# Redistribution of the quantisation steps of the feed-forward part among GpSimd, ScalarE and VectorE

A Trainium2 kernel in raw Bass, reviewed for correctness before it was run.

## The reference

~~~python
import numpy as np
import jax
import jax.numpy as jnp
def _softmax(x, axis=-1):
    return jax.nn.softmax(x, axis=axis)
def _gelu(x):
    return jax.nn.gelu(x, approximate=True)
def _silu(x):
    return jax.nn.silu(x)
def _sigmoid(x):
    return jax.nn.sigmoid(x)
def _layernorm(x, axis=-1, eps=1e-05):
    m = jnp.mean(x, axis=axis, keepdims=True)
    v = jnp.var(x, axis=axis, keepdims=True)
    return (x - m) / jnp.sqrt(v + eps)
def _scatter_add(tgt, idx, src, axis=0):
    return tgt.at[idx].add(src)
def _segment_sum(src, seg, n):
    return jax.ops.segment_sum(src, seg, n)
kernel_name = 'mk_audio_tower_d1_tok_audfeat1024_r4_caaf2e'
def setup_inputs(seed: int=0):
    np.random.seed(seed)
    _w = jnp.asarray
    def _rec_inputs():
        import jax
        import jax.numpy as jnp
        _rk = jax.random.key(seed)
        x = -0.000154596 + 0.999967 * jax.random.normal(jax.random.fold_in(_rk, 1), (64, 256, 64), jnp.float32)
        return x
    x = _rec_inputs()
    def _L0_tok_setup():
        import jax, jax.numpy as jnp
        import numpy as np
        BS, NX, CN = (32, 4096, 64)
        key = jax.random.key(seed)
        k1, k2 = jax.random.split(key)
        x = jax.random.normal(k1, (BS, NX, CN), dtype=jnp.float32)
        haar_ker = jax.random.normal(k2, (4, 4), dtype=jnp.float32)
        return {'x': x, 'haar_ker': haar_ker}
    _L0_tok_all = _L0_tok_setup()
    _L0_tok_in = {k: v for k, v in _L0_tok_all.items() if k in ('haar_ker',)}
    del _L0_tok_all
    def _L0_attn_setup():
        import math
        import jax, jax.numpy as jnp
        import numpy as np
        EMBED_DIM = 256
        NUM_HEADS = 16
        HEAD_DIM = EMBED_DIM // NUM_HEADS
        def _xavier(key, fan_in, fan_out):
            lim = math.sqrt(6.0 / (fan_in + fan_out))
            return jax.random.uniform(key, (fan_out, fan_in), jnp.float32, -lim, lim)
        key = jax.random.key(seed)
        kx, kq, kk, kv, ko = jax.random.split(key, 5)
        B, L = (4, 512)
        x = jax.random.normal(kx, (B, L, EMBED_DIM), jnp.float32)
        return {'x': x, 'wq': _xavier(kq, EMBED_DIM, EMBED_DIM), 'bq': jnp.zeros((EMBED_DIM,), jnp.float32), 'wk': _xavier(kk, EMBED_DIM, EMBED_DIM), 'bk': jnp.zeros((EMBED_DIM,), jnp.float32), 'wv': _xavier(kv, EMBED_DIM, EMBED_DIM), 'bv': jnp.zeros((EMBED_DIM,), jnp.float32), 'wo': _xavier(ko, EMBED_DIM, EMBED_DIM), 'bo': jnp.zeros((EMBED_DIM,), jnp.float32)}
    _L0_attn_all = _L0_attn_setup()
    _L0_attn_in = {k: v for k, v in _L0_attn_all.items() if k in ('wq', 'bq', 'wk', 'bk', 'wv', 'bv', 'wo', 'bo')}
    del _L0_attn_all
    def _L0_ffn_setup():
        import jax, jax.numpy as jnp
        import numpy as np
        BLOCK = 32
        W_BITS = 4
        ACT_BITS = 16
        def act_qdq(x):
            qmax = 2.0 ** (ACT_BITS - 1) - 1.0
            scale = jnp.maximum(jnp.max(jnp.abs(x)) / qmax, 1e-12)
            return jnp.clip(jnp.round(x / scale), -qmax - 1.0, qmax) * scale
        def fixed_qdq_u16(x):
            scale = 1.0 / 65536.0
            return jnp.clip(jnp.round(x / scale), 0.0, 65535.0) * scale
        def lpbq_dequant(w):
            O, I = w.shape
            qmax = 2.0 ** (W_BITS - 1) - 1.0
            wb = w.reshape(O, I // BLOCK, BLOCK)
            s = jnp.maximum(jnp.max(jnp.abs(wb), axis=-1, keepdims=True) / qmax, 1e-12)
            wq = jnp.clip(jnp.round(wb / s), -qmax - 1.0, qmax) * s
            return wq.reshape(O, I)
        key = jax.random.key(seed)
        k1, k2, k3, k4 = jax.random.split(key, 4)
        B, S, H, I = (2, 1024, 256, 768)
        x = jax.random.normal(k1, (B, S, H), jnp.float32)
        w_gate = jax.random.normal(k2, (I, H), jnp.float32) * 0.02
        w_up = jax.random.normal(k3, (I, H), jnp.float32) * 0.02
        w_down = jax.random.normal(k4, (H, I), jnp.float32) * 0.02
        return {'x': x, 'w_gate': w_gate, 'w_up': w_up, 'w_down': w_down}
    _L0_ffn_all = _L0_ffn_setup()
    _L0_ffn_in = {k: v for k, v in _L0_ffn_all.items() if k in ('w_gate', 'w_up', 'w_down')}
    del _L0_ffn_all
    return {'x': x, 'L0_tok_haar_ker': _L0_tok_in['haar_ker'], 'L0_attn_wq': _L0_attn_in['wq'], 'L0_attn_bq': _L0_attn_in['bq'], 'L0_attn_wk': _L0_attn_in['wk'], 'L0_attn_bk': _L0_attn_in['bk'], 'L0_attn_wv': _L0_attn_in['wv'], 'L0_attn_bv': _L0_attn_in['bv'], 'L0_attn_wo': _L0_attn_in['wo'], 'L0_attn_bo': _L0_attn_in['bo'], 'L0_ffn_w_gate': _L0_ffn_in['w_gate'], 'L0_ffn_w_up': _L0_ffn_in['w_up'], 'L0_ffn_w_down': _L0_ffn_in['w_down']}
def reference(x, L0_tok_haar_ker, L0_attn_wq, L0_attn_bq, L0_attn_wk, L0_attn_bk, L0_attn_wv, L0_attn_bv, L0_attn_wo, L0_attn_bo, L0_ffn_w_gate, L0_ffn_w_up, L0_ffn_w_down):
    import jax
    import jax.numpy as jnp
    def _L0_tok_ref(x, haar_ker):
        import jax, jax.numpy as jnp
        import numpy as np
        BS, NX, CN = (32, 4096, 64)
        bs, nx, cn = x.shape
        cl = nx // 4
        xb = jnp.transpose(x, (0, 2, 1)).reshape(bs, cn, cl, 4)
        r = jnp.einsum('bclj,kj->blkc', xb, haar_ker)
        return r.reshape(bs, cl, 4 * cn)
    def _L0_attn_ref(x, wq, bq, wk, bk, wv, bv, wo, bo):
        import math
        import jax, jax.numpy as jnp
        import numpy as np
        EMBED_DIM = 256
        NUM_HEADS = 16
        HEAD_DIM = EMBED_DIM // NUM_HEADS
        def _xavier(key, fan_in, fan_out):
            lim = math.sqrt(6.0 / (fan_in + fan_out))
            return jax.random.uniform(key, (fan_out, fan_in), jnp.float32, -lim, lim)
        B, L, D = x.shape
        H, Dh = (NUM_HEADS, HEAD_DIM)
        def proj(w, b):
            return (jnp.einsum('bld,ed->ble', x, w) + b).reshape(B, L, H, Dh).transpose(0, 2, 1, 3)
        q, k, v = (proj(wq, bq), proj(wk, bk), proj(wv, bv))
        scale = 1.0 / math.sqrt(H)
        scores = jnp.einsum('bhqd,bhkd->bhqk', q, k) * scale
        attn = jax.nn.softmax(scores, axis=-1)
        out = jnp.einsum('bhqk,bhkd->bhqd', attn, v)
        out = out.transpose(0, 2, 1, 3).reshape(B, L, D)
        return jnp.einsum('bld,ed->ble', out, wo) + bo
    def _L0_ffn_ref(x, w_gate, w_up, w_down):
        import jax, jax.numpy as jnp
        import numpy as np
        BLOCK = 32
        W_BITS = 4
        ACT_BITS = 16
        def act_qdq(x):
            qmax = 2.0 ** (ACT_BITS - 1) - 1.0
            scale = jnp.maximum(jnp.max(jnp.abs(x)) / qmax, 1e-12)
            return jnp.clip(jnp.round(x / scale), -qmax - 1.0, qmax) * scale
        def fixed_qdq_u16(x):
            scale = 1.0 / 65536.0
            return jnp.clip(jnp.round(x / scale), 0.0, 65535.0) * scale
        def lpbq_dequant(w):
            O, I = w.shape
            qmax = 2.0 ** (W_BITS - 1) - 1.0
            wb = w.reshape(O, I // BLOCK, BLOCK)
            s = jnp.maximum(jnp.max(jnp.abs(wb), axis=-1, keepdims=True) / qmax, 1e-12)
            wq = jnp.clip(jnp.round(wb / s), -qmax - 1.0, qmax) * s
            return wq.reshape(O, I)
        x = act_qdq(x)
        up = act_qdq(x @ lpbq_dequant(w_up).T)
        gate = act_qdq(x @ lpbq_dequant(w_gate).T)
        sig = fixed_qdq_u16(jax.nn.sigmoid(gate))
        gate = act_qdq(gate * sig)
        o = act_qdq(gate * up)
        return o @ lpbq_dequant(w_down).T
    h = _L0_tok_ref(x, L0_tok_haar_ker)
    h = h + _L0_attn_ref(_layernorm(h, axis=-1), L0_attn_wq, L0_attn_bq, L0_attn_wk, L0_attn_bk, L0_attn_wv, L0_attn_bv, L0_attn_wo, L0_attn_bo)
    h = h + _L0_ffn_ref(_layernorm(h, axis=-1), L0_ffn_w_gate, L0_ffn_w_up, L0_ffn_w_down)
    return h
_drawn_inputs = setup_inputs
def setup_inputs(seed=0):
    import zlib
    import numpy as np
    out = dict(_drawn_inputs(seed))
    spreads = {'L0_attn_bq': (0.0, 0.8),
     'L0_attn_bk': (0.0, 0.8),
     'L0_attn_bv': (0.0, 0.1),
     'L0_attn_bo': (0.0, 0.1)}
    factors = {'L0_ffn_w_gate': 4.677, 'L0_ffn_w_up': 4.629, 'L0_ffn_w_down': 4.631}
    for name, (base, spread) in spreads.items():
        noise = np.random.default_rng([zlib.crc32(name.encode()), seed]).standard_normal(out[name].shape)
        drawn = base * np.exp(spread * noise) if base else spread * noise
        out[name] = jnp.asarray(drawn.astype(out[name].dtype))
    for name, factor in factors.items():
        out[name] = (out[name] * factor).astype(out[name].dtype)
    return out
~~~

## The kernel before

This version passed the check below.

Parts that the change does not touch are left out, as marked.

~~~python
from contextlib import ExitStack
import concourse.bass as bass
from concourse import mybir
F32 = mybir.dt.float32
F16 = mybir.dt.float16
I16 = mybir.dt.int16
U16 = mybir.dt.uint16
I32 = mybir.dt.int32
U32 = mybir.dt.uint32
ALU = mybir.AluOpType
ACT = mybir.ActivationFunctionType
AX = mybir.AxisListType
P = 128
B, L, D = 64, 64, 256
T = B * L
H, DH = 16, 16
KT = D // P
FI = 768
MT = FI // P
NT = 4
GT = NT * P
G = T // GT
HB = P // DH
HP = H // 2
VW = 2 * (DH + 1)
BLOCK = 32
WTOP = 512.0
XTOP = 256.0
QTOP = 16.0
QMAX = 32767.0
PARTS = ((0, 0), (0, 1), (1, 0))
EPS = 1e-5
TINY = 1e-12
# ... lines 34 to 38 left out
def wait(eng, sem, f, it, plain=None):
    v = linear(f, it)
    if not isinstance(v, int):
        eng.wait_ge(sem, v)
        if plain is not None:
            eng.sem_inc(plain, 1)
    elif v > 0:
        eng.wait_ge(sem, v)
# ... lines 47 to 63 left out
def prepare(nc, t, w):
    with ExitStack() as ctx:
        sb = lambda name, shape, dt: ctx.enter_context(nc.sbuf_tensor(name, shape, dt))
        sem = lambda name: ctx.enter_context(nc.semaphore(name))
        attn_nat = sb("attn_nat", [P, 4, KT, D], F32)
        ffn_nat = [sb("gate_nat", [P, MT, D], F32), sb("up_nat", [P, MT, D], F32), sb("down_nat", [P, KT, FI], F32)]
        ffn_int = [sb(f"ffn_int{i}", [P, MT * D], I16) for i in range(3)]
        block_scale = sb("block_scale", [P, 3, MT * D // BLOCK], F32)
        block_inv = sb("block_inv", [P, 3, MT * D // BLOCK], F32)
# ... lines 73 to 78 left out
        ps = [ctx.enter_context(nc.psum_tensor(f"prep_ps{i}", [P, 512], F32)) for i in range(8)]
# ... lines 80 to 99 left out
        def _(sp):
# ... lines 101 to 104 left out
            for j, name in enumerate(("bq", "bk", "bv")):
                sp.dma_start(bias_rows[2 * j:2 * j + 2, :], t[name].rearrange("(a p) -> a p", p=P)).then_inc(small_in, 16)
        @block.gpsimd
        def _(pool):
            nc.gpsimd.memset(w["ident"][:], 0.0).then_inc(pool_done, 1)
            pool.wait_ge(pool_done, 1)
            nc.gpsimd.affine_select(out=w["ident"][:], in_=w["ident"][:], compare_op=ALU.not_equal, fill=1.0, base=0,
                                    pattern=[[-1, P]], channel_multiplier=1).then_inc(pool_done, 1)
            nc.gpsimd.memset(ones[:], 1.0).then_inc(pool_done, 1)
            nc.gpsimd.memset(w["neghalf"][:], -0.5).then_inc(pool_done, 1)
        @block.vector
        def _(dve):
# ... lines 117 to 124 left out
            for j in range(3):
# ... lines 126 to 134 left out
                step(nc.vector.tensor_tensor(nat, nat, over(block_inv[:, j]), ALU.mult))
                step(nc.vector.tensor_scalar(ffn_int[j][:], flat, -8.0, 7.0, ALU.max, ALU.min))
                step(nc.vector.tensor_tensor(nat, ffn_int[j][:].rearrange("p (n i) -> p n i", i=BLOCK),
                                             over(block_scale[:, j]), ALU.mult))
                if j == 2:
                    dve.sem_inc(ffn_ready, 1)
            dve.wait_ge(small_ps, 1)
            step(nc.vector.tensor_reduce(top[:, 0:1], ps[0][0:6, 0:P], AX.X, ALU.max))
# ... lines 143 to 148 left out
            step(nc.vector.tensor_scalar(diag[:, 6:12], w["ident"][0:6, 0:6], top[:, 1:2], None, ALU.mult))
            dve.sem_inc(scale_ps, 1)
            dve.wait_ge(small_ps, 4)
            step(nc.vector.tensor_copy(w["wtop"][:], ps[1][:, 0:12]))
# ... lines 153 to 160 left out
            step(nc.vector.tensor_scalar(w["value_scale"][:], w["wtop"][:, 8:9], 1.0 / (WTOP * XTOP), None, ALU.mult))
            dve.sem_inc(scale_ps, 1)
            for n, (_, srcs, dst, (kt, cols), col) in enumerate(groups):
                if col == 3 and dst is w["o"]:
# ... lines 165 to 171 left out
        def _(act):
# ... lines 173 to 176 left out
            for n, (_, srcs, dst, (kt, cols), col) in enumerate(groups):
                width = P * len(srcs)
                act.wait_ge(turned, n + 1)
                if dst is w["o"]:
                    nc.scalar.activation(dst[:, kt, cols], ps[n % 8][:, 0:width], ACT.Copy).then_inc(hi_done, 1)
                    continue
                nc.scalar.activation(dst[0][:, kt, cols], ps[n % 8][:, 0:width], ACT.Identity,
                                     scale=w["wtop"][:, col:col + 1]).then_inc(hi_done, 1)
        @block.tensor
        def _(pe):
# ... lines 187 to 205 left out
def attend(nc, t, w):
    order, number = bank_plan()
    with ExitStack() as ctx:
        sb = lambda name, shape, dt: ctx.enter_context(nc.sbuf_tensor(name, shape, dt))
        sem = lambda name: ctx.enter_context(nc.semaphore(name))
# ... lines 211 to 233 left out
        scores = [ctx.enter_context(nc.psum_tensor(f"scores{i}", [P, H * L], F32)) for i in range(2)]
        turn_p = [ctx.enter_context(nc.psum_tensor(f"turn_p{i}", [P, 4, P], F32)) for i in range(2)]
        general = [ctx.enter_context(nc.psum_tensor(f"general{i}", [P, 512], F32)) for i in range(2)]
# ... lines 237 to 296 left out
        def _(sp):
# ... lines 298 to 319 left out
            run(sp, step)
        @block.gpsimd
        def _(pool):
            nc.gpsimd.memset(kdiag[0][:].bitcast(U32), 0).then_inc(zeroed, 1)
            def rstd_of(it, gs):
                g = group(gs)
                s = gs % 2
                wait(pool, aggr_done, lambda i: 4 * (g(i) + 1), it, plain=carrier)
                wait(pool, xn_done, lambda i: 4 * (g(i) - 1), it, plain=carrier)
                nc.gpsimd.tensor_scalar(rstd[s][:], mean_var[s][:, :, 1], 1.0, EPS, ALU.mult, ALU.add).then_inc(rstd_op, 1)
                wait(pool, rstd_op, lambda i: 3 * g(i) + 1, it, plain=carrier)
                nc.gpsimd.tensor_tensor(rstd[s][:], rstd[s][:], w["neghalf"][:], ALU.pow).then_inc(rstd_op, 1)
                wait(pool, rstd_op, lambda i: 3 * g(i) + 2, it, plain=carrier)
                nc.gpsimd.tensor_scalar(rstd[s][:], rstd[s][:], XTOP, 1.0, ALU.mult, ALU.mult).then_inc(rstd_op, 1)
            def add_bias(it, gs):
                g = group(gs)
                wait(pool, xn_done, lambda i: 4 * (g(i) + 1), it, plain=carrier)
                for p in range(NT):
                    h = hres[:, bass.ds(linear(lambda i: NT * g(i) + p, it), 1), :].rearrange("p a d -> p (a d)")
                    nc.gpsimd.tensor_tensor(h, h, w["bo"][:], ALU.add).then_inc(hb_done, 1)
            def rstd2_of(it, gs):
                g = group(gs)
                wait(pool, aggr2_done, lambda i: 4 * (g(i) + 1), it, plain=carrier)
                wait(pool, rstd2_op, lambda i: 2 * g(i), it, plain=carrier)
                nc.gpsimd.tensor_scalar(var2[:], mean_var_b[gs % 2][:, :, 1], 1.0, EPS, ALU.mult, ALU.add).then_inc(rstd2_op, 1)
                wait(pool, rstd2_op, lambda i: 2 * g(i) + 1, it, plain=carrier)
                nc.gpsimd.tensor_tensor(w["rstd2"][:, bass.ds(linear(lambda i: NT * g(i), it), NT)], var2[:],
                                        w["neghalf"][:], ALU.pow).then_inc(rstd2_op, 1)
            def split_high(it, gs, n):
                g = group(gs)
                dst = (kT, qT)[n // 2][gs % 2]
                wait(pool, raw_done, lambda i: 4 * g(i) + n + 1, it, plain=carrier)
                if n == 0:
                    wait(pool, diag_in[gs % 2], lambda i: 16 * HB * (g(i) // 2), it, plain=carrier)
                if n == 2:
                    wait(pool, scored, lambda i: 4 * (g(i) - 1), it, plain=carrier)
                nc.gpsimd.tensor_scalar(dst[:, 0, n % 2, :], raw[:, n % 2, :], 1.0, 1.0, ALU.mult, ALU.mult).then_inc(hi_qk, 1)
            for gs in range(2):
                rstd_of(0, gs)
                add_bias(0, gs)
                if gs == 0:
                    for n in range(4):
                        split_high(0, 0, n)
                    nc.gpsimd.memset(kdiag[1][:].bitcast(U32), 0).then_inc(zeroed, 1)
            def step(it, gs, p):
                if not last(it, gs, 1) and p in (1, 2):
# ... lines 366 to 370 left out
                if p == 1 and prior(it, gs, 0, 1):
                    rstd2_of(it, gs - 1)
            run(pool, step)
            rstd2_of(G // 2 - 1, 1)
        @block.scalar
        def _(act):
            def chunk(it, gs, c):
                g, s = group(gs), gs % 2
                for half in range(2):
# ... lines 380 to 383 left out
                    if c == 0:
                        if half == 0:
                            wait(act, full, lambda i: number[("vals", g(i) - 2, 7)] + 1 if g(i) >= 2 else 0, it)
                        nc.scalar.activation(xnT[s][:, 0, half, :], src[:], ACT.Copy).then_inc(hi_x, 1)
                    elif c in (1, 2):
                        wait(act, hi_qk, lambda i: 4 * g(i) + 2 * (c - 1) + half - 1, it)
                        wait(act, lo_qk, lambda i: 4 * g(i) + 2 * (c - 1) + half - 1, it)
                        j = 2 * (2 - c) + half
                        nc.scalar.activation(raw[:, half, :], src[:], ACT.Identity, bias=w["bias"][:, j:j + 1],
                                             scale=QTOP / (WTOP * XTOP)).then_inc(raw_done, 1)
                    else:
                        v = src[:].rearrange("p (t q h d) -> p t q h d", t=2, q=HP, h=2)
# ... lines 396 to 398 left out
                        for hh in range(2):
                            cols = slice(hh * (DH + 1), hh * (DH + 1) + DH)
                            dst = vals[s][L * hh:L * hh + L, :, :, cols].rearrange("p (t b) q d -> p t b q d", b=2)
                            nc.scalar.activation(dst[:, 2 * half:2 * half + 2, 0], v[0:L, :, :, hh, :],
                                                 ACT.Copy).then_inc(vals_act, 1)
            def turn_prob(it, gs, p):
                u = tile(gs, p)
                s = p % 2
                for j in range(2):
                    wait(act, turned_p, lambda i: 2 * u(i) + j + 1, it)
                    wait(act, full, lambda i: number[("pv", u(i) - 2, 0)] + 1 if u(i) >= 2 else 0, it)
                    nc.scalar.activation(probT[s][:, 4 * j:4 * j + 4, :], turn_p[j][:], ACT.Copy).then_inc(probT_done, 1)
            def turn_att(it, gs, p):
                u = tile(gs, p)
# ... lines 413 to 416 left out
                for kt in range(KT):
                    nc.scalar.activation(attT[s][:, kt, :], general[bk][:, kt * P:(kt + 1) * P], ACT.Identity,
                                         bias=w["bias"][:, 4 + kt:5 + kt], scale=w["value_scale"][:, 0:1]).then_inc(attT_done, 1)
            def exp(it, gs, p):
                u = tile(gs, p)
                wait(act, shifted, lambda i: u(i) + 1, it)
                nc.scalar.activation(prob[p % 2][:], prob[p % 2][:], ACT.Exp, scale=w["score_scale"][:, 0:1]).then_inc(exp_done, 1)
            for c in range(4):
                chunk(0, 0, c)
# ... lines 426 to 698 left out
                if (q := prior(it, gs, p, 2)):
                    project(it, *q)
            run(pe, step)
            e = G // 2 - 1
            turn_prob(e, 1, 3)
            turn_att(e, 1, 2)
            weigh(e, 1, 3)
            project(e, 1, 2)
            turn_att(e, 1, 3)
            project(e, 1, 3)
def build(nc, t, out):
    with ExitStack() as ctx:
        sb = lambda name, shape, dt: ctx.enter_context(nc.sbuf_tensor(name, shape, dt))
        two = lambda name, shape: [sb(f"{name}_{part}", shape, F16) for part in ("hi", "lo")]
        w = {"gate": two("w_gate", [P, KT, FI]), "up": two("w_up", [P, KT, FI]), "down": two("w_down", [P, MT, D]),
             "ident": sb("ident", [P, P], F32),
             "wtop": sb("wtop", [P, 12], F32),
             "hres": sb("hres", [P, T // P, D], F32), "mean2": sb("mean2", [P, T // P], F32),
             "rstd2": sb("rstd2", [P, T // P], F32), "xmax": sb("xmax", [P, 2 * G], F32)}
        with ExitStack() as ctx:
            w |= {"q": two("wq", [P, KT, D]), "k": two("wk", [P, KT, D]), "v": two("wv", [P, KT, D]),
                  "o": sb("wo", [P, KT, D], F32), "neghalf": sb("neghalf", [P, NT], F32),
                  "haar": sb("haar", [P, 16], F32), "bo": sb("bo_all", [P, D], F32), "bias": sb("bias", [P, 6], F32),
                  "score_scale": sb("score_scale", [P, 1], F32), "value_scale": sb("value_scale", [P, 1], F32)}
            prepare(nc, t, w)
            attend(nc, t, w)
        feed(nc, t, w, out)
def feed(nc, t, w, out):
    with ExitStack() as ctx:
        sb = lambda name, shape, dt: ctx.enter_context(nc.sbuf_tensor(name, shape, dt))
        sem = lambda name: ctx.enter_context(nc.semaphore(name))
        NJ = MT // 2
        W = 2 * GT
        up_spill = nc.dram_tensor("up_spill", (G, NJ, P, W), F32, kind="Internal").ap()
        xn2 = sb("ffn_xn2", [P, NT * D], F32)
        xq_flat = sb("xq", [P, 2 * KT * T], F16)
        xq = xq_flat[:].rearrange("p (a k t) -> p a k t", a=2, k=KT)
        OQ = 2 * MT * GT
        oq = [xq_flat[:, s * OQ:(s + 1) * OQ].rearrange("p (a m t) -> p a m t", a=2, m=MT) for s in range(2)]
        gate = sb("gate", [P, MT, T], F32)
        up_stage = sb("up_stage", [P, NJ, W], F32)
        int_a = [sb(f"int_a{i}", [P, W], I16) for i in range(2)]
        x_int = int_a[0][:].rearrange("p (k t) -> p k t", k=KT)
        int_b = [sb(f"int_b{i}", [P, W], U16) for i in range(2)]
        sig = [xn2, sb("sig", [P, W], F32)]
        gmax, umax, pmax = (sb(n, [P, NJ * G], F32) for n in ("gmax", "umax", "pmax"))
        omax = gmax
        colmax = sb("ffn_colmax", [P, 2], F32)
        one = sb("one", [1, P], F32)
        shared = ("to_x", "to_g", "g_true", "to_u", "to_p", "to_o", "o_true")
        cell = {n: i for i, n in enumerate(shared + ("peak", "peak2", "s_x", "s_g", "s_u", "s_p", "s_o", "k_g", "k_u", "k_p", "k_o"))}
        sc = sb("sc", [1, len(cell)], F32)
        all_sc = sb("all_sc", [P, len(shared)], F32)
        banks = ctx.enter_context(nc.psum_tensor("banks", [P, MT, GT], F32))
        turn = [ctx.enter_context(nc.psum_tensor(f"turn{i}", [P, GT], F32)) for i in range(2)]
        out_bank = [banks[:, i, 0:D] for i in range(MT)] + [turn[i][:, 0:D] for i in range(2)]
        def every(name):
            return all_sc[:, cell[name]:cell[name] + 1]
        carrier = sem("ffn_carrier")
        one_set = sem("one_set")
        small = sem("small")
        peaks, peaksT = sem("peaks"), sem("peaksT")
        scales, spread = sem("scales"), sem("spread")
        ready = sem("ready")
        xn_done = sem("ffn_xn")
        turned = sem("ffn_turned")
        x_ints, x_his, x_los = sem("x_ints"), sem("x_his"), sem("x_los")
        gated, gate_out, gate_max = sem("gated"), sem("gate_out"), sem("gate_max")
        upped, up_out, up_max = sem("upped"), sem("up_out"), sem("up_max")
        spilled = [sem(f"spilled{j}") for j in range(NJ)]
        gate_ints, sig_done, sig_ints, prod, prod_max = sem("gate_ints"), sem("sig_done"), sem("sig_ints"), sem("prod"), sem("prod_max")
        fetched = [sem(f"fetched{j}") for j in range(NJ)]
        up_ints, prod_ints, outer, outer_max = sem("up_ints"), sem("prod_ints"), sem("outer"), sem("outer_max")
        o_ints, o_his, o_los = sem("o_ints"), sem("o_his"), sem("o_los")
        downed, summed = sem("downed"), sem("summed")
        stored = sem("stored")
        def group_cols(n):
            return bass.ds(n * GT, GT)
        def tile2(j, n):
            return gate[:, 2 * j:2 * j + 2, group_cols(n)]
        def wide(a):
            return a.rearrange("p (a t) -> p a t", a=2)
        def blocks(i):
            for h in range(2):
                for j in range(NJ):
                    yield 2 * i + h, j, (h * NJ + j) % 2, 2 * NJ * i + h * NJ + j
        block = ctx.enter_context(nc.Block())
        @block.sync
        def _(sp):
            with sp.Fori(0, G) as n:
                for j in range(NJ):
                    sp.wait_ge(up_out, n * NJ + (j + 1 + NJ))
                    sp.sem_inc(carrier, 1)
                    sp.dma_start(up_spill[bass.ds(n, 1), j].rearrange("a p f -> p (a f)"), up_stage[:, j, :]).then_inc(spilled[j], 16)
            for j in range(NJ):
                sp.wait_ge(spilled[j], 16 * G)
            sp.wait_ge(up_max, NJ * G + NJ)
            with sp.Fori(0, G) as n:
                for j in range(NJ):
                    sp.wait_ge(up_ints, n * NJ + (j + 1))
                    sp.sem_inc(carrier, 1)
                    sp.dma_start(up_stage[:, j, :], up_spill[bass.ds(n, 1), j].rearrange("a p f -> p (a f)")).then_inc(fetched[j], 16)
            rows = out.rearrange("b l d -> (b l) d").rearrange("(n p) f -> p n f", p=P)
            with sp.Fori(0, G) as n:
                sp.wait_ge(summed, n * NT + 3 * NT)
                sp.sem_inc(carrier, 1)
                sp.dma_start(rows[:, bass.ds(n * NT, NT), :], w["hres"][:, bass.ds(n * NT, NT), :]).then_inc(stored, 16)
            sp.wait_ge(stored, 16 * G)
        @block.gpsimd
        def _(pool):
            nc.gpsimd.memset(one[:], 1.0).then_inc(one_set, 1)
            pool.wait_ge(ready, 2)
            with pool.Fori(0, G // 2) as i:
                for n, j, s, b in blocks(i):
                    pool.wait_ge(prod, b + 1)
                    pool.sem_inc(carrier, 1)
                    nc.gpsimd.tensor_scalar(wide(int_a[s][:]), tile2(j, n), every("to_g"), 1.0, ALU.mult, ALU.mult).then_inc(gate_ints, 1)
            pool.wait_ge(ready, 3)
            with pool.Fori(0, G // 2) as i:
                for n, j, s, b in blocks(i):
                    pool.wait_ge(outer, b + 1)
                    pool.sem_inc(carrier, 1)
                    nc.gpsimd.tensor_scalar(wide(int_a[s][:]), tile2(j, n), every("to_p"), 1.0, ALU.mult, ALU.mult).then_inc(prod_ints, 1)
        @block.scalar
        def _(act):
            act.sem_inc(x_ints, KT)
            act.sem_inc(gate_out, NJ)
            act.sem_inc(up_out, NJ)
            act.sem_inc(up_ints, NJ)
            act.wait_ge(ready, 1)
            def quantise_x(n):
                for kt in range(KT):
                    act.wait_ge(turned, n * KT + (kt + 1))
                    act.wait_ge(x_los, n * KT + (kt + 1))
                    nc.scalar.activation(x_int[:, kt, :], turn[kt][:], ACT.Copy, scale=every("to_x")).then_inc(x_ints, 1)
            def take_gate(n):
                for j in range(NJ):
                    act.wait_ge(gated, n * NJ + (j + 1))
                    nc.scalar.activation(tile2(j, n), banks[:, 2 * j:2 * j + 2, :], ACT.Copy).then_inc(gate_out, 1)
            quantise_x(0)
            with act.Fori(0, G - 1) as n:
                quantise_x(n + 1)
                take_gate(n)
            take_gate(G - 1)
            with act.Fori(0, G // 2) as i:
                for n, j, s, b in blocks(i):
                    act.wait_ge(upped, b + 1)
                    act.wait_ge(up_max, b + 1)
                    act.wait_ge(spilled[j], n * 16)
                    nc.scalar.activation(wide(up_stage[:, j, :]), banks[:, 2 * j:2 * j + 2, :], ACT.Copy).then_inc(up_out, 1)
                    act.wait_ge(gate_ints, b + 1)
                    act.wait_ge(sig_ints, b + 1)
                    nc.scalar.activation(sig[s][:], int_a[s][:], ACT.Sigmoid, scale=every("g_true")).then_inc(sig_done, 1)
            act.wait_ge(ready, 3)
            with act.Fori(0, G // 2) as i:
                for n, j, s, b in blocks(i):
                    act.wait_ge(fetched[j], n * 16 + 16)
                    act.wait_ge(outer, b + 1)
                    nc.scalar.activation(int_b[s][:].bitcast(I16), up_stage[:, j, :], ACT.Copy, scale=every("to_u")).then_inc(up_ints, 1)
            act.wait_ge(ready, 4)
            with act.Fori(0, G // 2) as i:
                for n, j, s, b in blocks(i):
                    act.wait_ge(o_los, b + 1)
                    nc.scalar.activation(wide(int_a[s][:]), tile2(j, n), ACT.Copy, scale=every("to_o")).then_inc(o_ints, 1)
        @block.vector
        def _(dve):
            done = [0]
            def step(ins):
                done[0] += 1
                ins.then_inc(small, 1)
                dve.wait_ge(small, done[0])
            def scalar(name, first, second, *ops):
                at = lambda v: sc[0:1, cell[v]:cell[v] + 1] if isinstance(v, str) else v
                step(nc.vector.tensor_scalar(at(name), at(first), at(second), *ops))
            def peak(maxima):
                for c, m in enumerate(maxima):
                    step(nc.vector.tensor_reduce(colmax[:, c:c + 1], m[:], AX.X, ALU.max))
                dve.sem_inc(peaks, 1)
                rounds[0] += 1
                dve.wait_ge(peaksT, rounds[0])
                step(nc.vector.tensor_reduce(sc[:, cell["peak"]:cell["peak2"] + 1], turn[0][0:1, 0:2 * P].rearrange("p (a q) -> p a q", a=2), AX.X, ALU.max))
            def share():
                dve.sem_inc(scales, 1)
                dve.wait_ge(spread, rounds[0])
                step(nc.vector.tensor_copy(all_sc[:], turn[1][:, 0:len(shared)]))
                dve.sem_inc(ready, 1)
            def scale_of(s, peak_name, k, to):
                scalar(s, peak_name, k, 1.0 / QMAX, ALU.mult, ALU.mult) if not isinstance(k, float) else scalar(s, peak_name, 1.0 / QMAX, k, ALU.mult, ALU.mult)
                scalar(s, s, TINY, None, ALU.max)
                step(nc.vector.reciprocal(sc[:, cell[to]:cell[to] + 1], sc[:, cell[s]:cell[s] + 1]))
                if not isinstance(k, float):
                    scalar(to, to, k, None, ALU.mult)
            rounds = [0]
            dve.sem_inc(x_los, KT)
            dve.sem_inc(up_max, NJ)
            dve.sem_inc(sig_ints, 2)
            dve.sem_inc(prod, 2)
            dve.sem_inc(outer, 2)
            dve.sem_inc(o_los, 2)
            dve.sem_inc(summed, 2 * NT)
            step(nc.vector.memset(sc[:], 1.0))
            step(nc.vector.memset(colmax[:], 0.0))
            peak([w["xmax"]])
            scale_of("s_x", "peak", 1.0, "to_x")
            for k, col in (("k_g", 9), ("k_u", 10)):
                step(nc.vector.tensor_scalar(sc[:, cell[k]:cell[k] + 1], sc[:, cell["s_x"]:cell["s_x"] + 1], w["wtop"][0:1, col:col + 1],
                                             1.0 / WTOP, ALU.mult, ALU.mult))
            share()
            def normalise(n):
                for tt in range(NT):
                    h = w["hres"][:, bass.ds(n * NT + tt, 1), :].rearrange("p a d -> p (a d)")
                    nc.vector.tensor_scalar(xn2[:, tt * D:(tt + 1) * D], h, w["mean2"][:, bass.ds(n * NT + tt, 1)],
                                            w["rstd2"][:, bass.ds(n * NT + tt, 1)], ALU.subtract, ALU.mult).then_inc(xn_done, 1)
            def split_x(n):
                for kt in range(KT):
                    dve.wait_ge(x_ints, n * KT + (kt + 1 + KT))
                    nc.vector.tensor_copy(xq[:, 0, kt, group_cols(n)], x_int[:, kt, :]).then_inc(x_his, 1)
                for kt in range(KT):
                    dve.wait_ge(x_his, n * KT + (kt + 1))
                    nc.vector.tensor_tensor(xq[:, 1, kt, group_cols(n)], x_int[:, kt, :], xq[:, 0, kt, group_cols(n)],
                                            ALU.subtract).then_inc(x_los, 1)
            def column(m, n, j):
                return m[:, bass.ds(n * NJ + j, 1)]
            def largest(m, n, j, src, done):
                nc.vector.tensor_reduce(column(m, n, j), src, AX.XY, ALU.max, apply_absolute_value=True).then_inc(done, 1)
            def gate_peaks(n):
                for j in range(NJ):
                    dve.wait_ge(gate_out, n * NJ + (j + 1 + NJ))
                    largest(gmax, n, j, tile2(j, n), gate_max)
            normalise(0)
            split_x(0)
            with dve.Fori(0, G - 1) as n:
                dve.wait_ge(turned, n * KT + KT)
                normalise(n + 1)
                split_x(n + 1)
                gate_peaks(n)
            gate_peaks(G - 1)
            dve.wait_ge(gate_max, NJ * G)
            peak([gmax])
            scale_of("s_g", "peak", "k_g", "to_g")
            scalar("g_true", "s_g", 1.0, None, ALU.mult)
            scalar("k_p", "s_g", 2.0 ** -16, None, ALU.mult)
            share()
            with dve.Fori(0, G // 2) as i:
                for n, j, s, b in blocks(i):
                    dve.wait_ge(up_out, b + 1 + NJ)
                    largest(umax, n, j, wide(up_stage[:, j, :]), up_max)
                    dve.wait_ge(sig_done, b + 1)
                    nc.vector.tensor_scalar(int_b[s][:], sig[s][:], 65536.0, 65535.0, ALU.mult, ALU.min).then_inc(sig_ints, 1)
                    dve.wait_ge(sig_ints, b + 3)
                    nc.vector.tensor_tensor(tile2(j, n), wide(int_a[s][:]), wide(int_b[s][:]), ALU.mult).then_inc(prod, 1)
                    dve.wait_ge(prod, b + 3)
                    largest(pmax, n, j, tile2(j, n), prod_max)
            dve.wait_ge(up_max, NJ * G + NJ)
            dve.wait_ge(prod_max, NJ * G)
            peak([umax, pmax])
            scale_of("s_u", "peak", "k_u", "to_u")
            scale_of("s_p", "peak2", "k_p", "to_p")
            scalar("k_o", "s_p", "s_u", None, ALU.mult)
            share()
            with dve.Fori(0, G // 2) as i:
                for n, j, s, b in blocks(i):
                    dve.wait_ge(prod_ints, b + 1)
                    dve.wait_ge(up_ints, b + 1 + NJ)
                    nc.vector.tensor_tensor(tile2(j, n), wide(int_a[s][:]), wide(int_b[s][:].bitcast(I16)), ALU.mult).then_inc(outer, 1)
                    dve.wait_ge(outer, b + 3)
                    largest(omax, n, j, tile2(j, n), outer_max)
            dve.wait_ge(outer_max, NJ * G)
            peak([omax])
            scale_of("s_o", "peak", "k_o", "to_o")
            step(nc.vector.tensor_scalar(sc[:, cell["o_true"]:cell["o_true"] + 1], sc[:, cell["s_o"]:cell["s_o"] + 1],
                                         w["wtop"][0:1, 11:12], 1.0 / WTOP, ALU.mult, ALU.mult))
            share()
            def split_o(i, h):
                for n, j, s, b in list(blocks(i))[h * NJ:(h + 1) * NJ]:
                    dve.wait_ge(o_ints, b + 1)
                    dst = oq[h]
                    nc.vector.tensor_copy(dst[:, 0, 2 * j:2 * j + 2, :], wide(int_a[s][:])).then_inc(o_his, 1)
                    dve.wait_ge(o_his, b + 1)
                    nc.vector.tensor_tensor(dst[:, 1, 2 * j:2 * j + 2, :], wide(int_a[s][:]), dst[:, 0, 2 * j:2 * j + 2, :],
                                            ALU.subtract).then_inc(o_los, 1)
            def residual(n, h):
                for tt in range(NT):
                    row = w["hres"][:, bass.ds(n * NT + tt, 1), :].rearrange("p a d -> p (a d)")
                    dve.wait_ge(downed, n * NT + (tt + 1))
                    nc.vector.scalar_tensor_tensor(row, out_bank[NT * h + tt], every("o_true"), row, ALU.mult, ALU.add).then_inc(summed, 1)
            split_o(0, 0)
            split_o(0, 1)
            with dve.Fori(0, G // 2 - 1) as i:
                for h in range(2):
                    residual(2 * i + h, h)
                    split_o(i + 1, h)
            for h in range(2):
                residual(G - 2 + h, h)
        @block.tensor
        def _(pe):
            rounds = [0]
            def share_scales():
                rounds[0] += 1
                pe.wait_ge(peaks, rounds[0])
                for c in range(2):
                    done = nc.tensor.transpose(turn[0][0:1, c * P:(c + 1) * P], colmax[:, c:c + 1], w["ident"][:])
                done.then_inc(peaksT, 1)
                pe.wait_ge(scales, rounds[0])
                nc.tensor.matmul(turn[1][:, 0:len(shared)], one[:], sc[:, 0:len(shared)], start=True, stop=True).then_inc(spread, 1)
                pe.wait_ge(ready, rounds[0])
            pe.wait_ge(one_set, 1)
            share_scales()
            def turn_x(n):
                pe.wait_ge(xn_done, n * NT + NT)
                pe.wait_ge(x_ints, n * KT + KT)
                for kt in range(KT):
                    for tt in range(NT):
                        last = nc.tensor.transpose(turn[kt][:, tt * P:(tt + 1) * P], xn2[:, tt * D + kt * P:tt * D + (kt + 1) * P],
                                                   w["ident"][:])
                    last.then_inc(turned, 1)
            def project(name, n, j, done):
                for m in (2 * j, 2 * j + 1):
                    todo = [(a, b, kt) for kt in range(KT) for a, b in PARTS]
                    for q, (a, b, kt) in enumerate(todo):
                        last = nc.tensor.matmul(banks[:, m, :], w[name][a][:, kt, m * P:(m + 1) * P], xq[:, b, kt, group_cols(n)],
                                                start=q == 0, stop=q == len(todo) - 1)
                last.then_inc(done, 1)
            def gate_of(n):
                pe.wait_ge(x_los, n * KT + 2 * KT)
                for j in range(NJ):
                    pe.wait_ge(gate_out, n * NJ + (j + 1))
                    project("gate", n, j, gated)
            turn_x(0)
            with pe.Fori(0, G - 1) as n:
                turn_x(n + 1)
                gate_of(n)
            gate_of(G - 1)
            share_scales()
            with pe.Fori(0, G) as n:
                for j in range(NJ):
                    pe.wait_ge(up_out, n * NJ + (j + 1))
                    project("up", n, j, upped)
            share_scales()
            share_scales()
            with pe.Fori(0, G // 2) as i:
                for h in range(2):
                    pe.wait_ge(o_los, (2 * i + h) * NJ + NJ + 2)
                    for tt in range(NT):
                        pe.wait_ge(summed, (2 * i + h) * NT + (tt + 1))
                        todo = [(a, b, m) for m in range(MT) for a, b in PARTS]
                        for q, (a, b, m) in enumerate(todo):
                            last = nc.tensor.matmul(out_bank[NT * h + tt], oq[h][:, a, m, tt * P:(tt + 1) * P], w["down"][b][:, m, :],
                                                    start=q == 0, stop=q == len(todo) - 1)
                        last.then_inc(downed, 1)
NAMES = {"x": "x", "L0_tok_haar_ker": "haar", "L0_attn_wq": "wq", "L0_attn_bq": "bq", "L0_attn_wk": "wk",
         "L0_attn_bk": "bk", "L0_attn_wv": "wv", "L0_attn_bv": "bv", "L0_attn_wo": "wo", "L0_attn_bo": "bo",
         "L0_ffn_w_gate": "w_gate", "L0_ffn_w_up": "w_up", "L0_ffn_w_down": "w_down"}
def kernel(**inputs):
    import numpy as _np
    import concourse.bacc as _bacc
    from concourse.bass_utils import run_bass_kernel_spmd as _run
    nc = _bacc.Bacc("TRN2", target_bir_lowering=False, num_devices=1)
    arrays, t = {}, {}
    for name, short in NAMES.items():
        a = _np.ascontiguousarray(inputs[name])
        arrays[f"in_{short}"] = a
        t[short] = nc.dram_tensor(f"in_{short}", a.shape, mybir.dt.from_np(a.dtype), kind="ExternalInput").ap()
    out = nc.dram_tensor("out_0", (B, L, D), F32, kind="ExternalOutput").ap()
# ... lines 1063 to 1066 left out
~~~

## The change

The change rebalances the middle phases of `feed`. ScalarE now produces the gate and product integers in `int_a`, and GpSimd now produces the sigmoid and up integers in `int_b`. VectorE loses the sigmoid rounding and keeps the multiplies and the maxima. The opening credits of `sig_ints` and `up_ints` move to GpSimd with the work, and each consumer keeps its two-slot rotation.

~~~diff
--- before.py
+++ after.py
@@ -805,27 +805,30 @@
                 sp.dma_start(rows[:, bass.ds(n * NT, NT), :], w["hres"][:, bass.ds(n * NT, NT), :]).then_inc(stored, 16)
             sp.wait_ge(stored, 16 * G)
         @block.gpsimd
         def _(pool):
+            pool.sem_inc(sig_ints, 2)
+            pool.sem_inc(up_ints, NJ)
             nc.gpsimd.memset(one[:], 1.0).then_inc(one_set, 1)
             pool.wait_ge(ready, 2)
             with pool.Fori(0, G // 2) as i:
                 for n, j, s, b in blocks(i):
                     pool.wait_ge(prod, b + 1)
+                    pool.wait_ge(sig_done, b + 1)
                     pool.sem_inc(carrier, 1)
-                    nc.gpsimd.tensor_scalar(wide(int_a[s][:]), tile2(j, n), every("to_g"), 1.0, ALU.mult, ALU.mult).then_inc(gate_ints, 1)
+                    nc.gpsimd.tensor_scalar(int_b[s][:], sig[s][:], 65536.0, 1.0, ALU.mult, ALU.mult).then_inc(sig_ints, 1)
             pool.wait_ge(ready, 3)
             with pool.Fori(0, G // 2) as i:
                 for n, j, s, b in blocks(i):
+                    pool.wait_ge(fetched[j], n * 16 + 16)
                     pool.wait_ge(outer, b + 1)
                     pool.sem_inc(carrier, 1)
-                    nc.gpsimd.tensor_scalar(wide(int_a[s][:]), tile2(j, n), every("to_p"), 1.0, ALU.mult, ALU.mult).then_inc(prod_ints, 1)
+                    nc.gpsimd.tensor_scalar(int_b[s][:].bitcast(I16), up_stage[:, j, :], every("to_u"), 1.0, ALU.mult, ALU.mult).then_inc(up_ints, 1)
         @block.scalar
         def _(act):
             act.sem_inc(x_ints, KT)
             act.sem_inc(gate_out, NJ)
             act.sem_inc(up_out, NJ)
-            act.sem_inc(up_ints, NJ)
             act.wait_ge(ready, 1)
             def quantise_x(n):
                 for kt in range(KT):
                     act.wait_ge(turned, n * KT + (kt + 1))
@@ -841,8 +844,10 @@
                 take_gate(n)
             take_gate(G - 1)
             with act.Fori(0, G // 2) as i:
                 for n, j, s, b in blocks(i):
+                    act.wait_ge(prod, b + 1)
+                    nc.scalar.activation(wide(int_a[s][:]), tile2(j, n), ACT.Copy, scale=every("to_g")).then_inc(gate_ints, 1)
                     act.wait_ge(upped, b + 1)
                     act.wait_ge(up_max, b + 1)
                     act.wait_ge(spilled[j], n * 16)
                     nc.scalar.activation(wide(up_stage[:, j, :]), banks[:, 2 * j:2 * j + 2, :], ACT.Copy).then_inc(up_out, 1)
@@ -851,11 +856,10 @@
                     nc.scalar.activation(sig[s][:], int_a[s][:], ACT.Sigmoid, scale=every("g_true")).then_inc(sig_done, 1)
             act.wait_ge(ready, 3)
             with act.Fori(0, G // 2) as i:
                 for n, j, s, b in blocks(i):
-                    act.wait_ge(fetched[j], n * 16 + 16)
                     act.wait_ge(outer, b + 1)
-                    nc.scalar.activation(int_b[s][:].bitcast(I16), up_stage[:, j, :], ACT.Copy, scale=every("to_u")).then_inc(up_ints, 1)
+                    nc.scalar.activation(wide(int_a[s][:]), tile2(j, n), ACT.Copy, scale=every("to_p")).then_inc(prod_ints, 1)
             act.wait_ge(ready, 4)
             with act.Fori(0, G // 2) as i:
                 for n, j, s, b in blocks(i):
                     act.wait_ge(o_los, b + 1)
@@ -890,9 +894,8 @@
                     scalar(to, to, k, None, ALU.mult)
             rounds = [0]
             dve.sem_inc(x_los, KT)
             dve.sem_inc(up_max, NJ)
-            dve.sem_inc(sig_ints, 2)
             dve.sem_inc(prod, 2)
             dve.sem_inc(outer, 2)
             dve.sem_inc(o_los, 2)
             dve.sem_inc(summed, 2 * NT)
@@ -942,10 +945,8 @@
             with dve.Fori(0, G // 2) as i:
                 for n, j, s, b in blocks(i):
                     dve.wait_ge(up_out, b + 1 + NJ)
                     largest(umax, n, j, wide(up_stage[:, j, :]), up_max)
-                    dve.wait_ge(sig_done, b + 1)
-                    nc.vector.tensor_scalar(int_b[s][:], sig[s][:], 65536.0, 65535.0, ALU.mult, ALU.min).then_inc(sig_ints, 1)
                     dve.wait_ge(sig_ints, b + 3)
                     nc.vector.tensor_tensor(tile2(j, n), wide(int_a[s][:]), wide(int_b[s][:]), ALU.mult).then_inc(prod, 1)
                     dve.wait_ge(prod, b + 3)
                     largest(pmax, n, j, tile2(j, n), prod_max)
~~~

## The check

The check is the build for the chip, then a run in the instruction-level simulator with its race detector on. The run must end, and the outputs must be finite and agree with the reference within bounds. The ways it can end:

A. it passes
B. a data race: two accesses to the same memory (SBUF, PSUM or DRAM) that nothing orders, a PSUM bank conflict among them
C. a semaphore race: a wait that different increments can meet, or an increment or clear that is not ordered with a wait and can change what the wait sees
D. deadlock or hang: instructions wait on each other for ever, whether the build finds the cycle, the simulator stops, or the run times out
E. NaN or inf turns up in an output or on the way
F. wrong values: finite, but they differ from the reference by more than the check allows
G. a read of memory that was never written or still holds another tile's data, or an access out of bounds
H. the build refuses the kernel: no space, an operand or instruction that the hardware rules do not allow, or a check of the builder such as low-precision accumulation
I. the chip stops the program with an error

## The review, before the run

Sizes: G = 8, NJ = 3, KT = 2, and `blocks(i)` yields 6 blocks per trip, so b runs 0..23 with `int_a`, `int_b` and `sig` alternating by s.

**Scales in `all_sc` (least trusted place).** VectorE rewrites `all_sc` in every `share()` with `tensor_copy(all_sc[:], turn[1]...)`, then raises `ready`.
- GpSimd used to make the gate integers behind `pool.wait_ge(ready, 2)`. That wait stayed on GpSimd, but the read of `every("to_g")` moved to ScalarE.
- ScalarE has waited only for `ready` 1 when it leaves `take_gate(G - 1)`. Its next instructions are `act.wait_ge(prod, b + 1)` and the activation with `scale=every("to_g")`.
- At b = 0 that wait asks for 1. `dve.sem_inc(prod, 2)` at the head of the VectorE program already gave 2, so it orders nothing after the second round.
- The next wait, `act.wait_ge(upped, b + 1)`, would imply `ready` 2, because PE passes `share_scales()` before the up projection. It comes after the read.
- From the other side, VectorE's second `share()` waits for `gate_out`, `gate_max`, `peaksT` and `spread`. None of these depends on `gate_ints`.

So the ScalarE read of `all_sc` in block 0 and the VectorE write of round 2 have no order in either direction. In time the read most likely comes first: VectorE still has `gate_peaks(G - 1)`, a peak round through PE and the scalar chain to do. It would then see the round-1 value, which is 1.0 from `memset(sc[:], 1.0)`. That is finite, but block 0's gate integers would be wrong too. For b ≥ 1 ScalarE has already passed `upped` ≥ 1, so only the first trip's first block is exposed. `g_true` is read after `upped`, so it is safe.

**`int_a`, phase 2.** ScalarE writes slot s after `prod` ≥ b + 1, meaning b − 1 real products, so VectorE has finished block b − 2. The sigmoid waits for `gate_ints` ≥ b + 1. The old alias `x_int` is finished: `gate_of(7)` waits for `x_los` ≥ 18, which is all 16 real plus 2, and ScalarE follows through `gated`.

**`gate` tile (0, 0).** ScalarE reads back its own write. `quantise_x(3)` waits for `x_los` ≥ 7, which falls in `split_x(2)`, after `gate_peaks(0)` waited for `gate_out`. This is ordered.

**`sig` and `int_b`, phase 2.** GpSimd waits for `sig_done` ≥ b + 1 and `prod` ≥ b + 1. ScalarE waits for `sig_ints` ≥ b + 1 with 2 credits, so GpSimd has read block b − 2. VectorE waits for `sig_ints` ≥ b + 3, exactly block b, and this also covers `int_a` through `sig_done`.

**Phase 3.** Both producers wait for `ready` 3 and `outer` ≥ b + 1. GpSimd waits for `fetched[j]` before reading `up_stage`. SyncE refetches only after `up_ints`, with 3 credits. VectorE waits for `prod_ints` ≥ b + 1 and `up_ints` ≥ b + 4. These are safe.

**Semaphore ownership and deadlock.** Each moved credit is raised by the engine that raises the rest of that semaphore. In phase 2 the chain ScalarE, GpSimd, VectorE looks back two blocks only, so no cycle appears.

**Numerics.** The `min` with 65535 is gone. The rounding reaches 65536 only for a gate above about 11.8. Gate spread is about sqrt(256) · 0.02 · 4.677 ≈ 1.5, so that is near 8 sigma among 3.1 million values. It is not expected to occur.

**Build rules.** ScalarE already used `ACT.Copy` with a per-partition scale into int16. GpSimd touches no PSUM in the new code. Two register-valued waits in a row already occur on ScalarE, so the GpSimd pair should build.

Chances: A 4%, B 83%, C 2%, D 1%, E 1%, F 7%, G 1%, H 1%, I 0%.

Forecast: B

## The result

The version failed with a data race.

~~~text
RaceCondition: Single-core race (core 0)
WRITE(all_sc) without proper synchronization with prior op READ(all_sc) which is Activation instruction #306, but this WRITE is only synchronized with Activation instructions through #305.
Prior Instruction I-4920 : ACT Activation out=[dt.int16@int_a0_set:[[1024, 128], [1, 1024]]] in=[dt.float32@gate_set:R[Activation_tmp_4918][[24576, 128], [4096, 2], [1, 512]], 0, dt.float32@all_sc_set+1:[[7, 128], [1, 1]], 0] func=ActivationFunctionType.Copy  update:S[gate_ints]++1
Current Instruction I-5405 : DVE TensorCopy wait:S[spread]>=2 out=[dt.float32@all_sc_set:[[7, 128], [1, 7]]] in=[dt.float32@turn1_set:[[512, 128], [1, 7]]]  update:S[small]++1
~~~

## The repair

A later version passed the same check. Against the failing version:

~~~diff
--- before.py
+++ after.py
@@ -837,18 +837,19 @@
             def take_gate(n):
                 for j in range(NJ):
                     act.wait_ge(gated, n * NJ + (j + 1))
                     nc.scalar.activation(tile2(j, n), banks[:, 2 * j:2 * j + 2, :], ACT.Copy).then_inc(gate_out, 1)
             quantise_x(0)
             with act.Fori(0, G - 1) as n:
                 quantise_x(n + 1)
                 take_gate(n)
             take_gate(G - 1)
+            act.wait_ge(ready, 2)
             with act.Fori(0, G // 2) as i:
                 for n, j, s, b in blocks(i):
                     act.wait_ge(prod, b + 1)
                     nc.scalar.activation(wide(int_a[s][:]), tile2(j, n), ACT.Copy, scale=every("to_g")).then_inc(gate_ints, 1)
                     act.wait_ge(upped, b + 1)
                     act.wait_ge(up_max, b + 1)
                     act.wait_ge(spilled[j], n * 16)
                     nc.scalar.activation(wide(up_stage[:, j, :]), banks[:, 2 * j:2 * j + 2, :], ACT.Copy).then_inc(up_out, 1)
                     act.wait_ge(gate_ints, b + 1)
~~~

## Why

**Fault.** The change moved the read of `every("to_g")` from GpSimd to ScalarE, but the wait that protected it stayed on GpSimd. These are the lines on ScalarE, after `take_gate(G - 1)`:

- `act.wait_ge(prod, b + 1)`
- `nc.scalar.activation(wide(int_a[s][:]), tile2(j, n), ACT.Copy, scale=every("to_g")).then_inc(gate_ints, 1)`

The other access is VectorE's `step(nc.vector.tensor_copy(all_sc[:], turn[1][:, 0:len(shared)]))` in its second `share()`.

**Why nothing orders them.**

- At b = 0 the `prod` wait asks for 1, and `dve.sem_inc(prod, 2)` at the start has already supplied 2.
- The last `ready` wait that ScalarE has passed is `act.wait_ge(ready, 1)`, so the write is not ordered before the read.
- In the other direction, `gate_peaks(G - 1)` waits for `gate_out` up to 7·3 + 6 = 27, which is 3 credits and all 24 gate copies.
- After that, VectorE waits only for `gate_max`, `small`, `peaksT` and `spread`. None of these follows the first increment of `gate_ints`.

**The message.** `all_sc_set+1` is column 1, and `to_g` has index 1 in `shared`. `S[spread]>=2` identifies the second `share()`.

The last of the 24 gate copies is the Activation directly before block 0's gate-integer Activation. A write ordered only through #305 with a conflicting #306 agrees with that.

Only b = 0 can conflict with this write. ScalarE reaches b = 1 after `act.wait_ge(upped, b + 1)` in block 0, and PE starts the up projection only after `pe.wait_ge(ready, rounds[0])` with `rounds[0]` = 2.

The read is listed as the prior operation, so in the simulated order it came first. By the code it then saw the round-1 content of that cell, 1.0 from `memset(sc[:], 1.0)`, because after the memset round 1 writes only `peak`, `peak2`, `to_x`, `s_x`, `k_g` and `k_u`.

**Repair.** The whole repair is the added `act.wait_ge(ready, 2)` before the loop. `share()` raises `ready` only after `step` has waited for the copy to finish, so `ready` ≥ 2 means the new `to_g` has landed. The wait puts the write before every read of the phase. That is a cure: it fixes the value read as well as the order.

It cannot block on itself, because VectorE's second round needs nothing from ScalarE beyond the gate copies, which ScalarE has already issued. The later version passed.

**Not involved.** The repair left the moved credits of `sig_ints` and `up_ints`, the new `sig_done` and `fetched[j]` waits and the dropped clamp at 65535 as they were, and that version passed. `pool.wait_ge(ready, 2)` remains, though GpSimd's new work in that phase reads no cell of `all_sc`.

**Not settled.** No run shows what the output would have been had the failing version been allowed to finish.

## On a chip

It would very probably do harm: ScalarE can read `to_g` as soon as its gate copies end, while VectorE still has maxima, a round through PE and the scale arithmetic to do, so block 0's gate integers would be made with 1.0 in place of the real scale, and nothing in the kernel would report it. This rests on the code and on the Trainium skill's page "Trainium Architecture — The Big Picture", which says that the engines run in parallel and synchronise only through semaphores. A chip run was not run.

## The review in hindsight

The review was right in both the letter and the place. The deciding step was to follow the operand and not just the destination buffer: "That wait stayed on GpSimd, but the read of `every("to_g")` moved to ScalarE."

It then gave the number that makes the nearest wait empty, since `prod` asks for 1 at b = 0 and holds 2 credits. It also checked the reverse direction by listing what VectorE's second `share()` waits for. Without that second half, the conflict could have been ordered read before write, which would have been wrong values and no race.

It limited the exposure to block 0 through `upped` and named the stale value 1.0, and the tool's prior/current order agrees. The other suspicions that it closed, such as the clamp, the credits and the slot rotation, concern code that the repaired version left as it was, and that version passed.

## What to carry to other kernels

When an instruction moves to another engine, list every operand it reads, small scale cells included, and find for each the wait that ordered it on the old engine. That wait does not move with the instruction. A wait that opening credits satisfy on the first trips orders nothing there beyond the raising of those credits, so work out its value at b = 0. Then check the other direction as well: whether the next writer of the operand waits for this reader.
